# A change to a kernel

A Trainium2 kernel in Tile. Each change is traced through the code before it is run; then its result is given, and at the end why.

## The inputs

The reference program's inputs, by name, type and shape:

~~~text
x: float32 [2, 128, 256]
ctx_1024: float32 [2, 2048, 128]
mask_BxS2_bf1: bool [2, 2048]
L0_xattn_Wq: float32 [256, 2048]
L0_xattn_Wk: float32 [128, 1024]
L0_xattn_Wv: float32 [128, 1024]
L0_xattn_Wo: float32 [2048, 256]
L0_attn_W_in: float32 [256, 512]
L0_attn_conv_w: float32 [256, 256, 4]
L0_attn_conv_b: float32 [256]
L0_attn_W_x: float32 [256, 160]
L0_attn_W_dt: float32 [128, 256]
L0_attn_b_dt: float32 [256]
L0_attn_A_log: float32 [256, 16]
L0_attn_D: float32 [256]
L0_attn_W_out: float32 [256, 256]
L0_ffn_w1: float32 [1024, 256]
L0_ffn_w2: float32 [256, 1024]
L1_xattn_Wq: float32 [256, 256]
L1_xattn_bq: float32 [256]
L1_xattn_Wk: float32 [128, 256]
L1_xattn_bk: float32 [256]
L1_xattn_Wv: float32 [128, 256]
L1_xattn_bv: float32 [256]
L1_xattn_Wkv_dca: float32 [128, 512]
L1_xattn_bkv_dca: float32 [512]
L1_xattn_qn_w: float32 [16]
L1_xattn_qn_b: float32 [16]
L1_xattn_kn_w: float32 [16]
L1_xattn_kn_b: float32 [16]
L1_xattn_kn_dca_w: float32 [16]
L1_xattn_kn_dca_b: float32 [16]
L1_xattn_Wo: float32 [256, 256]
L1_xattn_bo: float32 [256]
L1_attn_qkv: float32 [256, 768]
L1_attn_o_proj: float32 [256, 256]
L1_attn_gamma: float32 [256]
L1_attn_beta: float32 [256]
L1_ffn_gate_W_packed: int32 [2048, 128]
L1_ffn_gate_scales: float32 [2048, 8]
L1_ffn_up_W_packed: int32 [2048, 128]
L1_ffn_up_scales: float32 [2048, 8]
L1_ffn_down_W_packed: int32 [256, 1024]
L1_ffn_down_scales: float32 [256, 64]
L2_xattn_Wq: float32 [256, 2048]
L2_xattn_Wk: float32 [128, 1024]
L2_xattn_Wv: float32 [128, 1024]
L2_xattn_Wo: float32 [2048, 256]
L2_attn_q_w: float32 [256, 256]
L2_attn_q_b: float32 [256]
L2_attn_k_w: float32 [256, 256]
L2_attn_k_b: float32 [256]
L2_attn_v_w: float32 [256, 256]
L2_attn_v_b: float32 [256]
L2_attn_o_w: float32 [256, 256]
L2_attn_o_b: float32 [256]
L2_attn_q_norm_gamma: float32 [16]
L2_attn_q_norm_beta: float32 [16]
L2_attn_k_norm_gamma: float32 [16]
L2_attn_k_norm_beta: float32 [16]
L2_ffn_norm_w: float32 [256]
L2_ffn_router_w: float32 [32, 256]
L2_ffn_w1: float32 [32, 256, 256]
L2_ffn_w2: float32 [32, 128, 256]
L2_ffn_sg: float32 [256, 256]
L2_ffn_su: float32 [256, 256]
L2_ffn_sd: float32 [256, 256]
L3_xattn_Wq: float32 [256, 2048]
L3_xattn_Wk: float32 [128, 1024]
L3_xattn_Wv: float32 [128, 1024]
L3_xattn_Wo: float32 [2048, 256]
L3_attn_in_proj_w: float32 [1288, 256]
L3_attn_out_proj_w: float32 [256, 512]
L3_attn_D: float32 [8]
L3_attn_dt_bias: float32 [8]
L3_attn_A_log: float32 [8]
L3_attn_bnorm_w: float32 [128]
L3_attn_cnorm_w: float32 [128]
L3_attn_ln_w: float32 [256]
L3_attn_ln_b: float32 [256]
L3_ffn_gate_w: float32 [8, 256]
L3_ffn_w13: float32 [8, 512, 256]
L3_ffn_w2: float32 [8, 256, 256]
L3_ffn_sw1: float32 [256, 256]
L3_ffn_sw2: float32 [256, 256]
L3_ffn_sw3: float32 [256, 256]
L3_ffn_expert_bias: float32 [8]
~~~

## The kernel

This version passes the check below. Parts that the changes do not touch are left out, as marked.

~~~python
import math
from contextlib import ExitStack
import numpy as np
import concourse.bass as bass
import concourse.tile as tile
from concourse import mybir
from concourse.masks import make_identity
F32 = mybir.dt.float32
F16 = mybir.dt.float16
BF16 = mybir.dt.bfloat16
I32 = mybir.dt.int32
U8 = mybir.dt.uint8
FP8 = mybir.dt.float8e4
AF = mybir.ActivationFunctionType
ALU = mybir.AluOpType
AX = mybir.AxisListType
P = 128
B = 2
T = 128
D = 256
S = 2048
NCH = 16
NEG = -1e30
RND = 1.5 * 2.0**23
SIZE = {F32: 4, I32: 4, mybir.dt.uint32: 4, F16: 2, BF16: 2, U8: 1}
XSLOTS = ((64, 8), (1024, 3))
SLOTS = ((64, 56), (512, 10), (1024, 11), (2048, 10), (4096, 13))
NE, NP, NT = 5, 2, 6
LAG, FREE = 4, 15
HI = (1, 1)
OS = 1
EXC = 0
HPX, HPB, HPS = 0, 0, 0
XS, XV, BG = 2, 2, 3
MXW = "xattn2"
PACE = {}
def bc(ap, axis, n):
    ap = ap.unsqueeze(axis)
    shape = list(ap.shape)
    shape[axis] = n
    return ap.to_broadcast(shape)
class Net:
    def __init__(self, tc, ctx, I):
        self.tc, self.nc, self.I = tc, tc.nc, I
        nc = self.nc
        self.c = ctx.enter_context(tc.tile_pool(name="cst", bufs=1))
        self.s = ctx.enter_context(tc.tile_pool(name="wrk", bufs=1))
        self.pp = ctx.enter_context(tc.tile_pool(name="psm", bufs=1, space=bass.MemoryType.PSUM))
        self.dr = ctx.enter_context(tc.tile_pool(name="drm", bufs=1, space=bass.MemoryType.DRAM))
        self.n = 0
        self.cx, self.kv, self.streams, self.done, self.busy = {}, {}, {}, set(), False
        self.idf = self.const("idf", [P, P], F32)
        make_identity(nc, self.idf)
        self.idb = self.const("idb", [P, P], BF16)
        nc.vector.tensor_copy(self.idb, self.idf)
        self.idh = self.const("idh", [P, P], F16)
        nc.vector.tensor_copy(self.idh, self.idf)
        self.ident = {F32: self.idf, BF16: self.idb, F16: self.idh}
        self.ones = self.const("ones", [P, P], F32)
        nc.gpsimd.memset(self.ones, 1.0)
        self.b14 = self.const("b14", [P, 1], F32)
        nc.gpsimd.memset(self.b14, 10.0 * math.log(2.0))
        self.oneb = self.const("oneb", [P, P], BF16)
        nc.gpsimd.memset(self.oneb, 1.0)
        self.iota = self.const("iota", [P, 32], F32)
        nc.gpsimd.iota(self.iota, [[1, 32]], base=0, channel_multiplier=0, allow_small_or_imprecise_dtypes=True)
        self.bmask = self.const("bmask", [P, 8], F32)
        nc.gpsimd.memset(self.bmask, 1.0)
        nc.gpsimd.affine_select(out=self.bmask, in_=self.bmask, compare_op=ALU.is_ge, fill=0.0, base=0,
                                pattern=[[-16, 8]], channel_multiplier=1)
        nc.gpsimd.affine_select(out=self.bmask, in_=self.bmask, compare_op=ALU.is_ge, fill=0.0, base=15,
                                pattern=[[16, 8]], channel_multiplier=-1)
        self.up = self.const("up", [P, P], F32)
        self.low = self.const("low", [P, P], F32)
        self.cmask = self.const("cmask", [P, P], F32)
        for m, base, step, cm, on, off in ((self.up, 0, 1, -1, 1.0, 0.0), (self.low, -1, -1, 1, 1.0, 0.0),
                                           (self.cmask, 0, -1, 1, 0.0, NEG)):
            nc.gpsimd.memset(m, on)
            nc.gpsimd.affine_select(out=m, in_=m, compare_op=ALU.is_ge, fill=off, base=base, pattern=[[step, P]],
                                    channel_multiplier=cm)
        self.fold = self.const("fold", [P, 64], F32)
        nc.vector.tensor_tensor(self.fold, self.idf[:, :64], self.idf[:, 64:], ALU.add)
    def name(self, s):
        self.n += 1
        return f"{s}_{self.n}"
    def const(self, tag, shape, dt):
        return self.c.tile(shape, dt, tag=tag, name=tag)
    def t(self, tag, shape, dt=F32, bufs=1):
        n = SIZE[dt]
        for k in shape[1:]:
            n *= k
        if self.th[3]:
            size, num = next((s, k) for s, k in XSLOTS if n <= s)
            return self.s.tile([P] + list(shape[1:]), dt, tag=f"x{size}", name=self.name(tag), bufs=num)[: shape[0]]
        size, num = next((s, k) for s, k in SLOTS if n <= s)
        return self.s.tile([P] + list(shape[1:]), dt, tag=f"s{size}", name=self.name(tag), bufs=num)[: shape[0]]
    def x_tile(self, b):
        return self.c.tile([P, D], F32, tag=f"x{b}", name=self.name("x"), bufs=2)
    def ps(self, shape=(P, 512), dt=F32):
        tag, k = (("xs", XS), ("bg", BG))[self.th[2]]
        return self.pp.tile(list(shape), dt, tag=tag, name=self.name(tag), bufs=k)
    def acc(self, shape):
        tag, k = (("xv", XV), ("bav", 1))[self.th[2]]
        return self.pp.tile(list(shape), F32, tag=tag, name=self.name(tag), bufs=k)
    def mm(self, out, lhsT, rhs, start, stop):
        self.nc.tensor.matmul(out, lhsT, rhs, start=start, stop=stop)
    def mm3(self, out, lh, ll, rh, rl, start, stop):
        self.mm(out, lh, rh, start, False)
        self.mm(out, lh, rl, False, False)
        self.mm(out, ll, rh, False, stop)
    def tr(self, out, in_):
        n = in_.shape[0]
        self.nc.tensor.transpose(out, in_, self.ident[in_.dtype][:n, :n])
    def split(self, src, hi, lo, scale=None, hi_eng="act", lo_eng="dve"):
        nc = self.nc
        if hi_eng == "act":
            if scale is None:
                nc.scalar.copy(hi, src)
            else:
                nc.scalar.mul(hi, src, scale)
        elif scale is None:
            nc.vector.tensor_copy(hi, src)
        else:
            nc.vector.tensor_scalar(hi, src, scale, None, ALU.mult)
        if scale is not None:
            nc.vector.scalar_tensor_tensor(lo, src, scale, hi, ALU.mult, ALU.subtract)
        elif lo_eng == "pool":
            nc.gpsimd.tensor_tensor(lo, src, hi, ALU.subtract)
        else:
            nc.vector.tensor_tensor(lo, src, hi, ALU.subtract)
    def load(self, tag, name, shape, dt=F32, bufs=1, src=None):
        t = self.t(tag, shape, dt, bufs)
        self.nc.sync.dma_start(t, self.I[name] if src is None else src)
        return t
    def rstd(self, out, var, eps, scale=1.0, tag="rs"):
        nc = self.nc
        n, p = var.shape[-1], var.shape[0]
        h = self.t(f"{tag}h{n}", [P, n], bufs=2)[:p]
        t = self.t(f"{tag}t{n}", [P, n], bufs=2)[:p]
        r = self.t(f"{tag}r{n}", [P, n], bufs=2)[:p]
        nc.vector.tensor_scalar(h, var, 0.5 * scale, 0.5 * eps, ALU.mult, ALU.add)
        ti, ri = t.bitcast(I32), r.bitcast(I32)
        nc.vector.tensor_scalar(ti, h.bitcast(I32), 1, None, ALU.arith_shift_right)
        nc.vector.tensor_scalar(ri, ti, -1.0, float(0x5F3759DF - (1 << 22) - (1 << 31)), ALU.mult, ALU.add)
        for k in range(3):
            if n == 1:
                nc.vector.scalar_tensor_tensor(t, r, h, r, ALU.mult, ALU.mult)
            else:
                nc.vector.tensor_tensor(t, r, r, ALU.mult)
                nc.vector.tensor_tensor(t, t, h, ALU.mult)
            nc.vector.scalar_tensor_tensor(out if k == 2 else r, t, 1.5, r, ALU.subtract, ALU.mult)
    def ln(self, out, x, b, eps=1e-5):
        nc = self.nc
        st = self.t("lnst", [P, 6])
        mv = self.t("lnmv", [P, 2])
        r = self.t("lnr", [P, 1])
        nc.vector.bn_stats(st, x)
        nc.vector.bn_aggr(mv, st)
        self.rstd(r, mv[:, 1:2], eps)
        nc.vector.tensor_scalar(out, x, mv[:, 0:1], r, ALU.subtract, ALU.mult)
    def xnorm(self, x, b):
        xn = self.t("xn", [P, D], bufs=2)
        self.ln(xn, x, b)
        return xn
    def transT(self, src, b, n=2):
        ps = self.ps([P, n, T])
        for k in range(n):
            self.tr(ps[:, k], src[:, k * P : (k + 1) * P])
        return ps
    def xT32(self, xn, b):
        ps = self.transT(xn, b)
        o = self.t("xT", [P, 2, T], bufs=2)
        self.nc.scalar.copy(o, ps)
        return o
    def xT16(self, xn, b):
        ps = self.transT(xn, b)
        h = self.t("xTh", [P, 2, T], F16, bufs=2)
        l = self.t("xTl", [P, 2, T], F16, bufs=2)
        self.split(ps, h, l)
        return h, l
    def prep_ctx(self, b):
        nc = self.nc
        idx = self.t("idx", [P, NCH])
        nc.gpsimd.iota(idx, [[1, NCH]], base=0, channel_multiplier=NCH, allow_small_or_imprecise_dtypes=True)
        I = self.I
        m8 = self.load("m8", "", [P, NCH], U8, src=I["maskN"][b])
        cn = [self.load("cn", "", [P, 8, P], src=I["ctxN"][b][:, 8 * k : 8 * k + 8]) for k in range(2)]
        hs = [slice(1024 * k, 1024 * k + 1024) for k in range(2)]
        mr = [self.load("mr", "", [P, 1024], U8, src=I["maskR"][b : b + 1, h].to_broadcast([P, 1024])) for h in hs]
        cT = [self.load("cT", "", [P, 1024], src=I["ctxT"][b][:, h]) for h in hs]
        mf = self.t("mf", [P, NCH])
# ... lines 192 to 195 left out
        mn = self.t("mn", [P, 1])
        nc.vector.tensor_reduce(mn, key, AX.X, ALU.min)
        ps = self.ps()
        self.tr(ps[:1, :P], mn)
        m1 = self.t("m1", [1, 1])
        nc.vector.tensor_reduce(m1, ps[:1, :P], AX.X, ALU.min)
        self.mm(ps[:, 256:257], self.ones[:1, :], m1, True, True)
        oh = self.t("oh", [P, NCH])
# ... lines 204 to 213 left out
        for k in range(2):
            cs = self.t("cs", [P, 1024])
            nc.vector.tensor_copy(cs, row.to_broadcast([P, 1024]))
            nc.vector.copy_predicated(cs, mr[k], cT[k])
            self.split(cs, h[:, hs[k]], l[:, hs[k]], lo_eng="pool")
        yield 8
        for k in range(2):
            js = slice(8 * k, 8 * k + 8)
            nc.vector.tensor_tensor(cn[k], cn[k], bc(mf[:, js], 2, P), ALU.mult)
            self.split(cn[k], ah[:, js, :P], al[:, js], lo_eng="pool")
        nc.vector.tensor_copy(ah[:, :, P], mf)
# ... lines 225 to 227 left out
    def wait(self, key):
        while key not in self.done:
            yield 1
    def xattn(self, b, x, L):
        nc = self.nc
        cTh, cTl, cah, cal = self.cx[b]
        I = self.I
# ... lines 235 to 238 left out
        xt = lambda tag, sh, dt=F32, k=1: self.s.tile(sh, dt, tag=tag, name=self.name(tag), bufs=k)
        ya = xt("xya", [P, D], F32, 2)
        def wload(g):
            s = st[g]
            s["wq"] = xt("xwq", [P, 2, D], F32, 2)
            nc.sync.dma_start(s["wq"], I[f"{L}_Wq"][:, :, g * D : (g + 1) * D])
            s["wk"] = xt("xwk", [P, P], F32, 2)
            nc.sync.dma_start(s["wk"], I[f"{L}_WkT"][:, g])
        def wload2(g):
            s = st[g]
            s["wv"] = xt("xwv", [P, P], F32, 2)
            nc.sync.dma_start(s["wv"], I[f"{L}_Wv"][:, g])
            s["wo"] = xt("xwo", [P, 2, D], F32, 2)
            nc.sync.dma_start(s["wo"], I[f"{L}_Wo"][:, 2 * g : 2 * g + 2])
        def qproj(g):
            s = st[g]
            wq = s.pop("wq")
            xg = self.pp.tile([P, 2 * T], F32, tag="xv", name=self.name("xv"), bufs=XV)
            for i in range(2):
                for c in range(2):
                    self.mm(xg[:, i * T : (i + 1) * T], wq[:, c, i * P : (i + 1) * P], xT[:, c], c == 0, c == 1)
            s["q32"] = xt("xq", [P, 2 * T], F32, 2)
            nc.scalar.copy(s["q32"], xg)
        def qk(g):
            s = st[g]
            xg = self.pp.tile([P, 2 * T], F32, tag="xv", name=self.name("xv"), bufs=XV)
            self.mm(xg, s.pop("wk"), s.pop("q32"), True, True)
            qh = xt("xqh", [P, 2 * T], F16, 2)
            ql = xt("xql", [P, 2 * T], F16, 2)
            self.split(xg, qh, ql)
            s["q"] = qh, ql
        def scores(h, k):
            qh, ql = (z[:, (h % 2) * T : (h % 2 + 1) * T] for z in st[h // 2]["q"])
            if k == 0:
                hd[h]["mx"] = xt("xmx", [P, 4], F32, 3)
            S_ = hd[h]["S", k] = xt("xE", [P, 1024], F32, NE)
            for a in range(2):
                pt = self.ps()
                r = slice(1024 * k + 512 * a, 1024 * k + 512 * a + 512)
                self.mm3(pt, qh, ql, cTh[:, r], cTl[:, r], True, True)
                nc.vector.tensor_scalar(S_[:, 512 * a : 512 * a + 512], pt, 1.0, -3e38, ALU.mult, ALU.max,
                                        accum_out=hd[h]["mx"][:, 2 * k + a : 2 * k + a + 1])
        def expo(h, k):
            if k == 0:
                m = xt("xm", [P, 2], F32, 3)
                nc.vector.tensor_reduce(m[:, :1], hd[h]["mx"], AX.X, ALU.max)
                nc.vector.tensor_scalar(m[:, 1:], m[:, :1], -sc, 10.0 * math.log(2.0), ALU.mult, ALU.add)
                hd[h]["m"] = m
            ex = hd[h].pop(("S", k))
            nc.scalar.activation(ex, ex, AF.Exp, bias=hd[h]["m"][:, 1:], scale=sc)
            hl = xt("xP", [P, 2, 1024], F16, NP)
            self.split(ex, hl[:, 0], hl[:, 1], hi_eng="act" if HI[k] else "dve", lo_eng="pool")
            pT = hd[h][k] = xt("xPT", [P, 16, T], F16, NT)
            nc.sync.dma_start(pT, hl.rearrange("p a s -> p (a s)"), transpose=True)
        def av(h, k):
            pT = hd[h].pop(k)
            if k == 0:
                hd[h]["pa"] = self.pp.tile([P, P + 1], F32, tag="xv", name=self.name("xv"), bufs=XV)
            pa = hd[h]["pa"]
            for j in range(8):
                c = 8 * k + j
                self.mm(pa, pT[:, j], cah[:, c], c == 0, False)
                self.mm(pa[:, :P], pT[:, j], cal[:, c], False, False)
                self.mm(pa, pT[:, 8 + j], cah[:, c], False, c == NCH - 1)
            if k == 0:
                return
            rs = xt("xrs", [P, 1], F32, 2)
            nc.vector.tensor_scalar(rs, pa[:, P:], 1e-30, None, ALU.max)
            nc.vector.reciprocal(rs, rs)
            if h % 2 == 0:
                st[h // 2]["o"] = xt("xo", [P, 2, P], F32, 2)
            nc.scalar.mul(st[h // 2]["o"][:, h % 2], pa[:, :P], rs)
        def otr(g):
            o = st[g].pop("o")
            xg = self.pp.tile([P, 2 * T], F32, tag="xv", name=self.name("xv"), bufs=XV)
            for i in range(2):
                self.tr(xg[:, i * T : (i + 1) * T], o[:, i])
            st[g]["oc"] = xt("xoc", [P, 2 * T], F32, 1)
            nc.scalar.copy(st[g]["oc"], xg)
        def vproj(g):
            xg = self.pp.tile([P, 2 * T], F32, tag="xv", name=self.name("xv"), bufs=XV)
            self.mm(xg, st[g].pop("wv"), st[g].pop("oc"), True, True)
            st[g]["OT"] = xt("xOT", [P, 2 * T], F32, 1)
            nc.scalar.copy(st[g]["OT"], xg)
        def oproj(g):
            OT, wo = st[g].pop("OT"), st[g].pop("wo")
            xg = self.pp.tile([P, D], F32, tag="xv", name=self.name("xv"), bufs=XV)
            for i in range(2):
                self.mm(xg, OT[:, i * T : (i + 1) * T], wo[:, i], i == 0, i == 1)
            out = self.x_tile(b) if g == 7 else ya
            nc.vector.tensor_tensor(out, xg, ya if g else x, ALU.add)
            return out
        ok = lambda h: 0 <= h < 16
# ... lines 332 to 336 left out
        for h in range(16 + LAG + 4):
            e = h - LAG
            if h % 2 == 0 and ok(h):
                if ok(h + 4):
                    wload(h // 2 + 2)
# ... lines 342 to 344 left out
            if ok(h - 1):
                expo(h - 1, 0)
            if ok(h) and ok(h + 2 - h % 2):
                (qk if h % 2 else qproj)(h // 2 + 1)
            if ok(e):
                av(e, 0)
            yield 3.3
            if e % 2 == 0 and ok(e - 2):
                otr(e // 2 - 1)
            if e % 2 and ok(e - 3):
                vproj((e - 3) // 2)
            if e % 2 == 0 and ok(e - 4):
                xo = oproj(e // 2 - 2)
            if ok(h):
                scores(h, 1)
            if ok(h - 1):
                expo(h - 1, 1)
            if ok(e):
                av(e, 1)
            if h == FREE:
                self.busy = False
                self.done.add("first")
            yield 3.3
        yield 2
        return xo
    def softplus(self, out, z, tag):
        nc = self.nc
        sh = list(z.shape)
        e, s, s2, p = (self.t(f"{tag}{k}", sh) for k in range(4))
        nc.vector.scalar_tensor_tensor(e, z, -1.0, z, ALU.mult, ALU.max)
        nc.scalar.activation(e, e, AF.Exp, scale=-1.0)
        nc.vector.tensor_scalar(s, e, 2.0, None, ALU.add)
        nc.vector.reciprocal(s, s)
        nc.vector.tensor_tensor(s, s, e, ALU.mult)
        nc.vector.tensor_tensor(s2, s, s, ALU.mult)
        nc.vector.tensor_scalar(p, s2, 1.0 / 13, None, ALU.mult)
        for k in (11, 9, 7, 5, 3):
            nc.vector.scalar_tensor_tensor(p, p, 1.0 / k, s2, ALU.add, ALU.mult)
        nc.vector.scalar_tensor_tensor(p, p, 1.0, s, ALU.add, ALU.mult)
        nc.vector.tensor_scalar(e, z, 0.0, None, ALU.max)
        nc.vector.scalar_tensor_tensor(out, p, 2.0, e, ALU.mult, ALU.add)
    def mamba(self, b, x):
        nc = self.nc
        t = lambda tag, sh, dt=F32: self.t(f"ma_{tag}", sh, dt)
        I = self.I
        vec = self.load("ma_vec", "L0a_vec", [P, 2, 19])
        Win = self.load("ma_Win", "L0a_Win", [P, 2, 512])
        conv = [self.load("ma_conv", "", [P, 4, D], src=I["L0a_conv"][:, c]) for c in range(2)]
        Wx = self.load("ma_Wx", "L0a_Wx", [P, 2, 192])
        Wdt = self.load("ma_Wdt", "L0a_Wdt", [P, D])
        Wout = self.load("ma_Wout", "L0a_Wout", [P, 2, D])
        cb, bdt, Dv = vec[:, :, 0], vec[:, :, 1], vec[:, :, 2]
        A = t("A", [P, 2, 16])
        nc.vector.tensor_scalar(A, vec[:, :, 3:], 88.7, None, ALU.min)
        nc.scalar.activation(A, A, AF.Exp)
        dm = t("dm", [P, 2, 16])
        nc.vector.reciprocal(dm, A)
        nc.vector.tensor_scalar(dm, dm, 200.0, None, ALU.mult)
        nc.vector.tensor_scalar(A, A, -1.0, None, ALU.mult)
        sel = t("sel", [64, 32], F16)
        nc.vector.tensor_tensor(sel, self.idf[:64, :32], self.idf[:64, 32:64], ALU.add)
        xn = self.xnorm(x, b)
        xT = self.xT32(xn, b)
        yield 5
        ps = self.ps([P, 4, T])
        for n in range(4):
            for c in range(2):
                self.mm(ps[:, n], Win[:, c, n * P : (n + 1) * P], xT[:, c], c == 0, c == 1)
        xcp = t("xcp", [P, 2, T + 3])
        nc.vector.memset(xcp[:, :, 0:3], 0.0)
        nc.scalar.copy(xcp[:, :, 3:], ps[:, 0:2])
        sr = t("sr", [P, 2, T])
        th = t("th", [P, 2, T])
        nc.scalar.activation(th, ps[:, 2:4], AF.Tanh, scale=0.5)
        nc.vector.scalar_tensor_tensor(sr, th, 1.0, ps[:, 2:4], ALU.add, ALU.mult)
        yield 4
        pc = self.ps([P, 2, T])
        for o in range(2):
            for c in range(2):
                for k in range(4):
                    self.mm(pc[:, o], conv[c][:, k, o * P : (o + 1) * P], xcp[:, c, k : k + T],
                            c == 0 and k == 0, c == 1 and k == 3)
        xs = t("xs", [P, 2, T])
        nc.vector.tensor_tensor(xs, pc, bc(cb, 2, T), ALU.add)
        th2 = t("th2", [P, 2, T])
        u = t("u", [P, 2, T])
        nc.scalar.activation(th2, xs, AF.Tanh, scale=0.5)
        nc.vector.tensor_scalar(u, xs, 0.5, None, ALU.mult)
        nc.vector.scalar_tensor_tensor(u, th2, 1.0, u, ALU.add, ALU.mult)
        yield 6
        pd = self.ps([P, 2, T])
        for c in range(2):
            self.mm(pd[:, 0], Wx[:, c, 0:P], u[:, c], c == 0, c == 1)
        for c in range(2):
            self.mm(pd[:64, 1], Wx[:, c, P : P + 64], u[:, c], c == 0, c == 1)
        dl = t("dl", [P, T])
        nc.scalar.copy(dl, pd[:, 0])
        bch = t("bch", [64, T], F16)
        nc.vector.tensor_copy(bch, pd[:64, 1])
        nc.vector.tensor_tensor(bch[32:64], pd[32:64, 1], bch[32:64], ALU.subtract)
        pe = self.ps([P, 2, T])
        for o in range(2):
            self.mm(pe[:, o], Wdt[:, o * P : (o + 1) * P], dl, True, True)
        z = t("z", [P, 2, T])
        nc.vector.tensor_tensor(z, pe, bc(bdt, 2, T), ALU.add)
        de = t("de", [P, 2, T])
        self.softplus(de, z, "ma_sp")
        du = t("du", [P, 2, T])
        nc.vector.tensor_tensor(du, de, u, ALU.mult)
        y = t("y", [P, 2, T])
        yield 12
        def bcast(n0):
            pb = self.ps([P, 4, T])
            for k in range(4):
                self.mm(pb[:, k], sel[:, n0 + k : n0 + k + 1].to_broadcast([64, P]), bch, True, True)
            return pb
        f = lambda a: a.rearrange("p n t -> p (n t)")
        for o in range(2):
            for half in range(2):
                n0 = 8 * half
                dA = t("dA", [P, 8, T])
                hB = t("hB", [P, 8, T])
                nc.vector.memset(dA[:, :, 0:1], 0.0)
                for n in range(8):
                    nc.vector.tensor_scalar(dA[:, n, 1:], de[:, o, 1:], dm[:, o, n0 + n : n0 + n + 1],
                                            A[:, o, n0 + n : n0 + n + 1], ALU.min, ALU.mult)
                nc.scalar.activation(dA[:, :, 1:], dA[:, :, 1:], AF.Exp)
                for n in range(0, 8, 4):
                    nc.vector.tensor_tensor(hB[:, n : n + 4], bcast(n0 + n), bc(du[:, o], 1, 4), ALU.mult)
                yield 4
                nc.vector.tensor_tensor_scan(f(hB), f(dA), f(hB), 0.0, ALU.mult, ALU.add)
                for n in range(0, 8, 4):
                    nc.vector.tensor_tensor(hB[:, n : n + 4], bcast(16 + n0 + n), hB[:, n : n + 4], ALU.mult)
                yh = t("yh", [P, T]) if half else y[:, o]
                nc.vector.tensor_reduce(yh, hB.rearrange("p n t -> p t n"), AX.X, ALU.add)
                if half:
                    nc.vector.tensor_tensor(y[:, o], y[:, o], yh, ALU.add)
                yield 5
            nc.vector.scalar_tensor_tensor(y[:, o], u[:, o], Dv[:, o : o + 1], y[:, o], ALU.mult, ALU.add)
        nc.vector.scalar_tensor_tensor(y, y, 0.5, sr, ALU.mult, ALU.mult)
        po = self.ps([P, D])
        for c in range(2):
            self.mm(po, y[:, c], Wout[:, c], c == 0, False)
        for c in range(2):
            self.mm(po[:, c * P : (c + 1) * P], xs[:, c], self.idf, False, c == 1)
        xo = self.x_tile(b)
        nc.vector.tensor_tensor(xo, po, x, ALU.add)
        yield 3
        return xo
    def prep_bit(self):
        nc = self.nc
        w = {}
        for i, (k, q, n) in enumerate((("w1", 2, 1024), ("w2", 8, D))):
            hf = [self.load("bt_w", "", [P, q // 2, n], src=self.I[f"L0f_{k}"][:, z * q // 2 : (z + 1) * q // 2])
                  .rearrange("p q n -> p (q n)") for z in range(2)]
            s = self.t("bt_s", [P, 2], bufs=2)
            for z in range(2):
                nc.vector.tensor_reduce(s[:, z : z + 1], hf[z], AX.X, ALU.add, apply_absolute_value=True)
            nc.vector.tensor_tensor(s[:, 0:1], s[:, 0:1], s[:, 1:2], ALU.add)
            pm = self.ps([P, 1])
            self.mm(pm, self.ones, s[:, 0:1], True, True)
            mean = self.const(f"bt_mean{i}", [P, 1], F32)
            nc.vector.tensor_scalar(mean, pm, 1.0 / (1024 * D), 1e-5, ALU.mult, ALU.max)
            sc = self.t("bt_sc", [P, 1], bufs=2)
            nc.vector.reciprocal(sc, mean)
            q8 = self.t(f"bt_{k}", [P, q, n], BF16)
            qf = q8.rearrange("p q n -> p (q n)")
            for z in range(2):
                nc.gpsimd.tensor_scalar(hf[z], hf[z], sc, RND, ALU.mult, ALU.add)
                nc.gpsimd.tensor_scalar(hf[z], hf[z], -RND, 1.0, ALU.add, ALU.mult)
                nc.gpsimd.tensor_scalar(qf[:, 1024 * z : 1024 * z + 1024], hf[z], 1.0, -1.0, ALU.min, ALU.max)
                yield 6
            w[k], w["m" + k] = q8, mean
        self.bw = w
        self.done.add("bit")
    def actquant(self, src, b, tag, n):
        nc = self.nc
        am = self.t(f"{tag}am", [P, 1])
        nc.vector.tensor_reduce(am, src, AX.X, ALU.max, apply_absolute_value=True)
        nc.vector.tensor_scalar(am, am, 1e-5, None, ALU.max)
        sc = self.t(f"{tag}sc", [P, 1])
        nc.vector.reciprocal(sc, am)
        nc.vector.tensor_scalar(sc, sc, 127.0, None, ALU.mult)
        nc.vector.tensor_scalar(am, am, 1.0 / 127.0, None, ALU.mult)
        q = self.t(f"{tag}q", [P, n], BF16)
        r = self.t(f"{tag}r", [P, n])
        nc.vector.tensor_scalar(r, src, sc, RND, ALU.mult, ALU.add)
        nc.vector.tensor_scalar(q, r, -RND, 127.0, ALU.add, ALU.min)
        return q, am
    def bitffn(self, b, x):
# ... lines 535 to 540 left out
        qT = self.t("bfqT", [P, 2, T], BF16)
        nc.scalar.copy(qT, pt)
        yield from self.wait("bit")
        w = self.bw
# ... lines 545 to 548 left out
        for o in range(2):
# ... lines 550 to 553 left out
            nc.vector.tensor_scalar(h[:, r], ph, am, None, ALU.mult)
            nc.scalar.activation(h2[:, r], ph, AF.Square, scale=am)
            self.gelu2(h[:, r], h[:, r], h2[:, r])
        yield 6
# ... lines 558 to 561 left out
        q2T = self.t("bfq2T", [P, 8, T], BF16)
        nc.scalar.copy(q2T, pt)
        yield 6
        py = self.ps([P, D])
        for k in range(8):
            self.mm(py, q2T[:, k], w["w2"][:, k], k == 0, k == 7)
        nc.vector.scalar_tensor_tensor(am2, am2, 0.5, w["mw2"], ALU.mult, ALU.mult)
        xo = self.x_tile(b)
        nc.vector.scalar_tensor_tensor(xo, py, am2, x, ALU.mult, ALU.add)
        yield 3
        return xo
    def gelu2(self, out, h, h2):
        nc = self.nc
        nc.vector.tensor_scalar(h2, h2, 0.044715, 1.0, ALU.mult, ALU.add)
        nc.vector.tensor_tensor(h2, h2, h, ALU.mult)
        nc.scalar.activation(h2, h2, AF.Tanh, scale=0.7978845608028654)
        nc.vector.scalar_tensor_tensor(out, h2, 1.0, h, ALU.add, ALU.mult)
    def center(self, w, n):
        nc = self.nc
        p = w.shape[0]
        g = w.rearrange("p (h d) -> p h d", d=16)
        m = self.t("ctr", [P, n], bufs=2)[:p]
        nc.vector.tensor_reduce(m, g, AX.X, ALU.add)
        nc.vector.tensor_scalar(m, m, 1.0 / 16, None, ALU.mult)
        nc.vector.tensor_tensor(g, g, bc(m, 2, 16), ALU.subtract)
    def ln16(self, k, g, bt, tag):
        nc = self.nc
        p = k.shape[0]
        k3 = k.rearrange("p (h d) -> p h d", d=16)
        sq = self.t(f"{tag}sq", [P, D])[:p]
        nc.scalar.activation(sq, k, AF.Square)
        v = self.t(f"{tag}v", [P, 16])[:p]
        nc.vector.tensor_reduce(v, sq.rearrange("p (h d) -> p h d", d=16), AX.X, ALU.add)
        self.rstd(v, v, 1e-6, 1.0 / 16)
        nc.vector.tensor_tensor(k3, k3, bc(v, 2, 16), ALU.mult)
        nc.vector.tensor_tensor(k3, k3, bc(g[:p], 1, 16), ALU.mult)
        nc.vector.tensor_tensor(k3, k3, bc(bt[:p], 1, 16), ALU.add)
    def prep_x1(self):
        nc = self.nc
        I = self.I
        bk = self.t("x1_bk", [P, D])
        nc.sync.dma_start(bk, I["L1x_bk"].to_broadcast([P, D]))
        self.center(bk, 16)
        wt = self.load("x1_wst", "L1x_kv", [P, 512])
        self.center(wt[:, :D], 16)
        wh = self.t("x1_kvh", [P, 512], F16)
        wl = self.t("x1_kvl", [P, 512], F16)
        self.split(wt, wh, wl, scale=256.0, hi_eng="dve")
        self.xw = self.dr.tile([P, 3, D], F32, tag="x1w", name="x1w")
        for b in range(B):
            KS = self.dr.tile([8, P, S], F16, tag=f"x1k{b}", name=f"x1k{b}")
            VS = self.dr.tile([8, P, NCH, 34], F32, tag=f"x1v{b}", name=f"x1v{b}")
            DS = self.dr.tile([P, 2, 2, 8, 16], F32, tag=f"x1d{b}", name=f"x1d{b}")
            KR = KS.rearrange("r (i k e) s -> k (r i) e s", i=2, k=4)
            nc.sync.dma_start(KR[3], I["ones16"].to_broadcast([16, 16, S]))
            V = [self.t("x1_V", [P, 4, 4, 34]) for _ in range(2)]
            for v in V:
                nc.vector.memset(v.rearrange("p r j (i e) -> p (r j i) e", e=17)[:, :, 16:17], 1.0)
            for a in range(4):
# ... lines 621 to 624 left out
                K = self.t("x1_K", [P, 4, D])
# ... lines 626 to 640 left out
                nc.scalar.activation(sq, K, AF.Square)
                nc.vector.tensor_reduce(v, sq.rearrange("p j (h d) -> p (j h) d", d=16), AX.X, ALU.add)
                self.rstd(v, v, 1e-6, 1.0 / 16)
                K3 = K.rearrange("p j (h d) -> p (j h) d", d=16)
                nc.gpsimd.tensor_tensor(K3, K3, bc(v, 2, 16), ALU.mult)
                yield 4
                for hf in range(2):
# ... lines 648 to 656 left out
            if b == 0:
                w = self.t("x1_w", [P, 3, D])
                nc.sync.dma_start(w[:, :2], I["L1x_Wq"])
                nc.sync.dma_start(w[:, 2], I["L1x_vec"][:, :D].to_broadcast([P, D]))
                self.center(w.rearrange("p c d -> p (c d)"), 48)
                nc.sync.dma_start(self.xw, w)
                Wd = self.load("x1_Wd", "L1x_kvd", [P, 512])
                bd = self.t("x1_bd", [P, 512])
                nc.sync.dma_start(bd, I["L1x_vec"][:, D : 3 * D].to_broadcast([P, 512]))
                kdn = self.t("x1_kdn", [P, 32])
                nc.sync.dma_start(kdn, I["L1x_vec2"][:, 320:352].to_broadcast([P, 32]))
                self.center(Wd[:, :D], 16)
                self.center(bd[:, :D], 16)
                rep = self.t("x1_rep", [16, 8, 16])
                nc.vector.tensor_copy(rep, bc(self.idf[:16, :16], 1, 8))
                yield 4
            cD = self.load("x1_cD", "", [P, 16], src=I["ctxD"][b])
# ... lines 674 to 678 left out
            KD = self.t("x1_KD", [P, 2, 2, 8, 16])
            for hf in range(2):
                pk = self.ps([P, 16])
                self.tr(pk, kv[:, hf * P : (hf + 1) * P])
                nc.vector.tensor_tensor(KD[:, 0, hf], bc(pk, 1, 8), bc(self.bmask, 2, 16), ALU.mult)
                pv = self.ps([P, P])
                self.mm(pv, rep.rearrange("p a k -> p (a k)"), kv[:, D + hf * P : D + (hf + 1) * P], True, True)
                nc.vector.tensor_tensor(KD[:, 1, hf], pv.rearrange("p (h d) -> p h d", d=16), bc(self.bmask, 2, 16), ALU.mult)
            nc.sync.dma_start(DS, KD)
            self.kv[b] = KS, VS, DS
            self.done.add(f"x1{b}")
            yield 4
    def prep_sa(self):
        nc = self.nc
        self.sw = self.dr.tile([2, P, 3, D], F32, tag="saw", name="saw")
        for i, k in enumerate("qk"):
            w = self.t("sa_w", [P, 3, D])
            nc.sync.dma_start(w[:, :2], self.I[f"L2a_{k}"])
            nc.sync.dma_start(w[:, 2], self.I["L2a_vec"][:, D * i : D * i + D].to_broadcast([P, D]))
            self.center(w.rearrange("p c d -> p (c d)"), 48)
            nc.sync.dma_start(self.sw[i], w)
            yield 4
        self.done.add("sa")
    def x1(self, b, x):
        nc = self.nc
        I = self.I
        M = P - 1
        t = lambda tag, sh, dt=F32: self.t(f"x1_{tag}", sh, dt)
        Wo = self.load("x1_Wo", "L1x_Wo", [P, 2, D])
        vec = t("vec", [P, 608])
        nc.sync.dma_start(vec[:, :352], I["L1x_vec2"].to_broadcast([P, 352]))
        nc.sync.dma_start(vec[:, 352:], I["L1x_vec"][:, 3 * D :].to_broadcast([P, D]))
        w = {k: vec[:, D + 16 * i : D + 16 * i + 16] for i, k in enumerate(("qw", "qb", "kw", "kb"))}
        w["bo"], w["bv"] = vec[:, :D], vec[:, 352:]
# ... lines 713 to 718 left out
        KD = self.load("x1_KD", "", [P, 2, 2, 8, 16], src=DSd)
        KD, VD = KD[:, 0], KD[:, 1]
# ... lines 721 to 728 left out
        qb = t("qb", [P, 16])
        nc.vector.tensor_tensor(qa, q3, bc(w["kb"], 1, 16), ALU.mult)
        nc.vector.tensor_reduce(qb, qa, AX.X, ALU.add)
        nc.vector.tensor_tensor(qa, q3, bc(w["kw"], 1, 16), ALU.mult)
        QS = t("QS", [P, 16, 64], F16)
        nc.vector.memset(QS[:, :, 50:], 0.0)
# ... lines 735 to 739 left out
        QB = t("QB", [P, 8, 2, T], F16)
        nc.gpsimd.memset(QB[0:64, :, 1], 0.0)
        nc.gpsimd.memset(QB[64:128, :, 0], 0.0)
        yield 8
        def stackq(r0, n):
            pt = self.ps([P, n, T], F16)
            for r in range(n):
                self.tr(pt[:, r], QS[:, 2 * (r0 + r) : 2 * (r0 + r) + 2].rearrange("p a e -> p (a e)"))
            nc.vector.tensor_copy(QB[0:64, r0 : r0 + n, 0], pt[0:64])
            nc.scalar.copy(QB[64:128, r0 : r0 + n, 1], pt[64:128])
        stackq(0, 8)
        pt = self.transT(q, b)
        qT = t("qT", [P, 2, T])
        nc.scalar.copy(qT, pt)
        pd = self.ps([P, 16, 16])
        for hf in range(2):
            self.mm(pd[:, 8 * hf : 8 * hf + 8], qT[:, hf], KD[:, hf].rearrange("p h k -> p (h k)"), True, True)
        md = t("md", [P, 16])
        ed = t("ed", [P, 16, 16])
        nc.vector.tensor_reduce(md, pd, AX.X, ALU.max)
        nc.vector.tensor_tensor(ed, pd, bc(md, 2, 16), ALU.subtract)
        nc.scalar.activation(ed, ed, AF.Exp, scale=0.25)
        nc.vector.tensor_reduce(md, ed, AX.X, ALU.add)
        nc.vector.reciprocal(md, md)
        nc.vector.tensor_tensor(ed, ed, bc(md, 2, 16), ALU.mult)
        pt = self.transT(ed.rearrange("p h k -> p (h k)"), b)
        eT = t("eT", [P, 2, T])
        nc.scalar.copy(eT, pt)
        po = self.ps([P, D])
        for hf in range(2):
# ... lines 770 to 776 left out
        V = {}
        def maxima(r, a):
            if a == 0:
                ks[r] = t("KS", [P, NCH, P], F16)
                nc.sync.dma_start(ks[r].rearrange("p j s -> p (j s)"), KSd[r])
            i, a = divmod(a, 4)
            pt = self.ps([P, 4, P])
            self.mm(pt[:, :, :M], QB[:, r, i], ks[r][:, 4 * a : 4 * a + 4, :M], True, True)
            nc.vector.tensor_reduce(mx[:, 2 * r + i, a : a + 1], pt[:, :, :M], AX.XY, ALU.max)
        def setmax(r):
            h = slice(2 * r, 2 * r + 2)
            nc.vector.tensor_reduce(m[:, h], mx[:, h], AX.X, ALU.max, negate=True)
            nc.vector.tensor_copy(QS[:, h, 50], m[:, h])
            nc.vector.tensor_tensor(QS[:, h, 51], m[:, h], QS[:, h, 50], ALU.subtract)
            stackq(r, 1)
        OT = []
        def weigh(r, a):
            if a == 0:
                V[r] = t("V", [P, NCH * 34 + 16])
                nc.sync.dma_start(V[r][:, : NCH * 34], VSd[r].rearrange("p j e -> p (j e)"))
                nc.gpsimd.memset(V[r][:, NCH * 34 :], 0.0)
                if r % 4 == 0:
                    OT.append(self.acc([P, 4, T]))
            pa = OT[-1]
            pt = self.ps([P, 2, 2, T])
            for k in range(2):
                self.mm(pt[:M, k], ks[r][:, 2 * a + k, :M], QB[:, r], True, True)
            e = t("e", [P, 2, 2, T])
            nc.scalar.activation(e[:M], pt[:M], AF.Exp, scale=0.25)
            for k in range(2):
                for i in range(2):
                    g = 32 * (2 * k + i)
                    o = 34 * (2 * a + k) + 17 * i
                    nc.tensor.matmul(pa[g : g + 32, r % 4], V[r][:M, o : o + 32], e[:M, k, i],
                                     start=(a == 0), stop=(a == 7), tile_position=(0, g))
            if r % 4 == 3 and a == 7:
                o = t("OT", [P, 4, T])
                nc.scalar.copy(o, pa)
                OT[-1] = o
        for r in range(10):
# ... lines 817 to 828 left out
        for r in range(8):
            self.mm(pf[:, 2 * r : 2 * r + 2].rearrange("p a e -> p (a e)"), OT[r // 4][:, r % 4], self.fold, True, True)
        nc.vector.reciprocal(md, pf[:, :, 16])
        o = t("o", [P, D])
        o3 = o.rearrange("p (h d) -> p h d", d=16)
        nc.vector.tensor_tensor(o3, pf[:, :, :16], bc(md, 2, 16), ALU.mult)
        nc.vector.tensor_tensor(o, o, od, ALU.add)
        oT = self.xT32(o, b)
        py = self.ps([P, D])
        for c in range(2):
            self.mm(py, oT[:, c], Wo[:, c], c == 0, c == 1)
        xo = self.x_tile(b)
        nc.vector.tensor_tensor(xo, py, w["bo"], ALU.add)
        nc.vector.tensor_tensor(xo, xo, x, ALU.add)
        yield 6
        return xo
    def causal(self, b, x):
# ... lines 846 to 849 left out
        vec = t("vec", [P, 2, D])
        nc.sync.dma_start(vec, self.I["L1a_vec"].to_broadcast([P, 2, D]))
        xn = self.xnorm(x, b)
        xa = t("xa", [P, D])
# ... lines 854 to 862 left out
        qk = t("qk", [P, 4, T])
        nc.scalar.copy(qk, pq)
        pv = self.ps([P, D])
        for c in range(2):
            self.mm(pv, xT[:, c], qkv[c][:, 512:], c == 0, c == 1)
        v = t("v", [P, D])
        nc.scalar.copy(v, pv)
        pc = self.ps([P, T])
        for c in range(2):
# ... lines 872 to 876 left out
        nc.vector.tensor_tensor(e, pc, self.cmask, ALU.add)
        nc.vector.tensor_reduce(m, e, AX.X, ALU.max)
        nc.vector.tensor_scalar(m, m, -1.0 / 16, None, ALU.mult)
        nc.scalar.activation(e, e, AF.Exp, bias=m, scale=1.0 / 16, accum_out=s)
        nc.vector.reciprocal(s, s)
        pt = self.transT(e, b, 1)
        eT = t("eT", [P, T])
        nc.scalar.copy(eT, pt[:, 0])
        yield 5
        po = self.ps([P, D])
# ... lines 887 to 890 left out
        oT = self.xT32(o, b)
        py = self.ps([P, D])
        for c in range(2):
            self.mm(py, oT[:, c], wo[:, c], c == 0, c == 1)
        xo = self.x_tile(b)
        nc.vector.tensor_tensor(xo, py, xn, ALU.add)
        yield 6
        return xo
    def dequant(self, W, c, a, sc, q):
# ... lines 900 to 906 left out
        w = self.t("fp_w", [P, q, 2, n])
        s3 = bc(sc.rearrange("p (q n) -> p q n", q=q), 2, 2)
        for z in range(q):
            nc.vector.scalar_tensor_tensor(w[:, z], f[:, z, :2], 4096.0, s3[:, z], ALU.mult, ALU.mult)
        w = w.rearrange("p q e n -> p (q e n)")
        hi, lo = (W[:, i].rearrange("p e n -> p (e n)") for i in range(2))
        nc.scalar.copy(hi, w)
        nc.gpsimd.tensor_tensor(lo, w, hi, ALU.subtract)
    def prep_fp4(self):
        nc = self.nc
        I = self.I
        self.fw = {k: self.dr.tile([4, P, 2, 2, 512], F16, tag=f"fw_{k}", name=f"fw_{k}") for k in "gud"}
        for blk in range(4):
            for k in "gud":
# ... lines 921 to 923 left out
                for g in range(8):
                    if k == "d":
                        src = I["L1f_ds"].rearrange("(q g) n -> g q n", g=8)[g : g + 1, 2 * blk : 2 * blk + 2]
                        nc.sync.dma_start(sc.rearrange("p (q n) -> p q n", q=2)[16 * g : 16 * g + 16],
                                          src.to_broadcast([16, 2, D]))
                    else:
                        nc.sync.dma_start(sc[16 * g : 16 * g + 16], I[f"L1f_{k}s"][g : g + 1, r].to_broadcast([16, 512]))
                a = self.t("fp_a", [P, 512], I32)
                W = self.t("fp_W", [P, 2, 2, 512], F16)
                self.dequant(W, c, a, sc, 2 if k == "d" else 1)
                nc.sync.dma_start(self.fw[k][blk], W)
                yield 6
        self.done.add("fp4")
    def fp4ffn(self, b, x):
# ... lines 938 to 946 left out
        yield from self.wait("fp4")
        py = self.acc([P, D])
        for n in range(0, 16, 4):
            W = {k: self.load("fp_W", "", [P, 2, 2, 512], F16, src=self.fw[k][n // 4]) for k in "gud"}
# ... lines 951 to 960 left out
            nc.scalar.mul(g, pg, 1.0 / 64)
            nc.scalar.activation(g2, pg, AF.Square, scale=1.0 / 64)
            yield 4
            self.gelu2(g, g, g2)
# ... lines 965 to 970 left out
            for i in range(4):
                self.mm3(py, ih[:, i], il[:, i], w[:, 0, i], w[:, 1, i], n + i == 0, n + i == 15)
            yield 5
        xo = self.x_tile(b)
        nc.vector.scalar_tensor_tensor(xo, py, 1.0 / (64 * 16), x, ALU.mult, ALU.add)
        yield 2
        return xo
    def selfattn(self, b, x):
# ... lines 979 to 981 left out
        vec = t("vec", [P, 576])
        nc.sync.dma_start(vec[:, :512], self.I["L2a_vec"][:, 512:].to_broadcast([P, 512]))
        nc.sync.dma_start(vec[:, 512:], self.I["L2a_vec2"].to_broadcast([P, 64]))
        w["bv"], w["bo"] = vec[:, :D], vec[:, D:512]
        for i, k in enumerate(("qg", "qb", "kg", "kb")):
# ... lines 987 to 1005 left out
        qT = t("qT", [P, 2, T])
        nc.scalar.copy(qT, pt)
        pk = self.transT(r["k"], b)
        KB = [t("KB", [P, 8, T]) for _ in range(2)]
        for hf in range(2):
            nc.vector.tensor_tensor(KB[hf], bc(pk[:, hf], 1, 8), bc(self.bmask, 2, T), ALU.mult)
        E = []
        m = t("m", [P, 16])
        s = t("s", [P, 16])
        for hf in range(2):
            e = t("e", [P, 8, T])
            for a in range(2):
# ... lines 1018 to 1020 left out
                self.mm(pc, qT[:, hf], KB[hf][:, z].rearrange("p h t -> p (h t)"), True, True)
                nc.vector.tensor_reduce(m[:, hs], pc, AX.X, ALU.max)
                nc.vector.tensor_tensor(e[:, z], pc, bc(m[:, hs], 2, T), ALU.subtract)
            nc.scalar.activation(e, e, AF.Exp, scale=0.25)
            nc.vector.tensor_reduce(s[:, 8 * hf : 8 * hf + 8], e, AX.X, ALU.add)
            E.append(e)
            yield 7
        nc.vector.reciprocal(s, s)
        po = self.acc([P, D])
        for h in range(0, 16, 4):
            pt = self.ps([P, 4, T])
            for i in range(4):
                self.tr(pt[:, i], E[h // 8][:, h % 8 + i])
            eT = t("eT", [P, 4, T])
            nc.scalar.copy(eT, pt)
            for i in range(4):
                d = slice(16 * (h + i), 16 * (h + i) + 16)
                self.mm(po[:, d], eT[:, i], r["v"][:, d], True, True)
            yield 3
        o = t("o", [P, 16, 16])
        nc.vector.tensor_tensor(o, po.rearrange("p (h d) -> p h d", d=16), bc(s, 2, 16), ALU.mult)
        oT = self.xT32(o.rearrange("p h d -> p (h d)"), b)
        py = self.ps([P, D])
# ... lines 1044 to 1087 left out
        nc.vector.tensor_reduce(m, pl, AX.X, ALU.max, negate=True)
        nc.scalar.activation(p, pl, AF.Exp, bias=m, accum_out=s)
# ... lines 1090 to 1103 left out
        py = self.acc([P, D])
        ps = self.ps([P, 2, 2, P])
# ... lines 1106 to 1127 left out
    def topidx(self, val, b):
        nc = self.nc
        m8 = self.t("m8", [P, 8])
        i8 = self.t("i8", [P, 8], mybir.dt.uint32)
        ix = self.t("ix", [P, 8])
        nc.vector.max(m8, val)
        nc.vector.max_index(i8, m8, val)
        nc.vector.tensor_copy(ix, i8)
        return ix
    def ssd(self, b, x):
# ... lines 1138 to 1150 left out
        nc.vector.tensor_scalar(w["A"], w["A"], -1.0, None, ALU.mult)
# ... lines 1152 to 1158 left out
        def proj(i):
            p = self.ps([P, cols[i][1]])
            for c in range(2):
                self.mm(p, uT[:, c], win[i][:, c], c == 0, c == 1)
            return p
# ... lines 1164 to 1176 left out
        nc.vector.tensor_tensor(dts, dts, w["A"], ALU.mult)
        R = t("R", [P, 8, T])
# ... lines 1179 to 1185 left out
        nc.scalar.activation(zz, pz, AF.Tanh, scale=0.5)
# ... lines 1187 to 1190 left out
        G = t("G", [P, T])
        nc.vector.tensor_tensor(G, pg, self.up, ALU.mult)
        yield 6
        E = t("E", [P, 8, T])
# ... lines 1195 to 1200 left out
        py = self.ps()
# ... lines 1202 to 1220 left out
    def qdq(self, out, v, n, eng2):
# ... lines 1222 to 1224 left out
        A = self.t("qd_A", [P, n * 32])
        v3 = v.rearrange("p (n k) -> p n k", k=32)
        nc.vector.tensor_reduce(am, v3, AX.X, ALU.max, apply_absolute_value=True)
# ... lines 1228 to 1238 left out
    def prep_mx(self):
        nc = self.nc
        self.mw = {}
        for k, n in (("w13", 8), ("w2", 4)):
            W = self.mw[k] = self.dr.tile([n, P, 2, 512], BF16, tag=f"mw_{k}", name=f"mw_{k}")
# ... lines 1244 to 1257 left out
    def mx(self, b, x):
# ... lines 1259 to 1272 left out
        nc.scalar.activation(sc, pl, AF.Tanh, scale=0.5)
# ... lines 1274 to 1278 left out
        DG = t("DG", [P, 2, 8, T], BF16)
# ... lines 1280 to 1292 left out
        def route(r):
            q = t("q", [P, 2, D], BF16)
            self.qdq(q.rearrange("p k d -> p (k d)"), r.rearrange("p k d -> p (k d)"), 16, nc.vector)
            M = []
# ... lines 1297 to 1305 left out
        M = route(r)
# ... lines 1307 to 1319 left out
        M = route(h)
        yield 8
        py = self.acc([P, D])
        ps = self.ps([P, 2, 2, P])
# ... lines 1324 to 1364 left out
    def other(self):
        return self.streams.get(1 - self.th[4], [0, 0, None, False])
    def swap(self):
        if self.th[4] is not None:
            self.th[2] = 1 if self.other()[2] != 1 else 0
# ... lines 1370 to 1385 left out
    def xattn0(self, b, x):
        return self.xattn(b, x, "L0")
    def xattn2(self, b, x):
        return self.xattn(b, x, "L2")
    def xattn3(self, b, x):
        return self.xattn(b, x, "L3")
    def back(self):
        for f in (lambda: self.prep_ctx(1), self.prep_bit, self.prep_x1, self.prep_sa, self.prep_fp4, self.prep_mx):
            self.th[6] = PACE.get((getattr(f, "__name__", "ctx"), 2), 1.0)
            if f == self.prep_mx and MXW:
                yield from self.wait(MXW)
            yield from f()
    def run(self, out):
        self.O = out
        self.drive([self.prep_ctx(0)])
        self.drive([self.chain(0), self.chain(1), self.back()])
def layout(inputs):
    A = {k: np.asarray(v) for k, v in inputs.items()}
# ... lines 1404 to 1419 left out
    def rows(w, q):
        return w.reshape(q, P, -1).transpose(1, 0, 2)
# ... lines 1422 to 1454 left out
    def pairs(g, u):
        return rows(np.stack([g.reshape(D, 2, P), u.reshape(D, 2, P)], 2).reshape(D, 512), 2)
# ... lines 1457 to 1472 left out
def kernel(**inputs):
    import concourse.bacc as bacc
    from concourse.bass_utils import run_bass_kernel_spmd
    arrays = layout(inputs)
    nc = bacc.Bacc("TRN2", target_bir_lowering=False, num_devices=1)
    I = {k: nc.dram_tensor(f"in_{k}", v.shape, mybir.dt.from_np(v.dtype), kind="ExternalInput").ap() for k, v in arrays.items()}
    out = nc.dram_tensor("out", (B, T, D), F32, kind="ExternalOutput").ap()
    with tile.TileContext(nc, schedule_with_timeline_sim=True) as tc:
        with ExitStack() as ctx:
            Net(tc, ctx, I).run(out)
    r = run_bass_kernel_spmd(nc, [{f"in_{k}": v for k, v in arrays.items()}], core_ids=[0])
    return r.results[0]["out"]
~~~

## The check

Each version is built for the chip and then run in the instruction-level simulator with its race detector on. The run must end, and the outputs must be finite and agree with the reference within bounds. A version can fail by a data race, a semaphore race, a deadlock, NaN or inf, wrong values, a read of memory that it has not written, or a refusal by the build. The simulator fills memory that was never written with NaN and refuses most reads of bytes that still belong to an earlier tile. Tile gives a tile its slot at its first write; tiles of one tag take their slots in the order in which the code first writes them, while other ready work may be reordered; a deadlock over slots is found when the kernel is built.

## Change 1, to the kernel above

~~~diff
--- before.py
+++ after.py
@@ -34,6 +34,7 @@
 XS, XV, BG = 2, 2, 3
 MXW = "xattn2"
 PACE = {}
+MC = (1, 1, 1, 1)
 def bc(ap, axis, n):
     ap = ap.unsqueeze(axis)
     shape = list(ap.shape)
@@ -397,9 +398,6 @@
         A = t("A", [P, 2, 16])
         nc.vector.tensor_scalar(A, vec[:, :, 3:], 88.7, None, ALU.min)
         nc.scalar.activation(A, A, AF.Exp)
-        dm = t("dm", [P, 2, 16])
-        nc.vector.reciprocal(dm, A)
-        nc.vector.tensor_scalar(dm, dm, 200.0, None, ALU.mult)
         nc.vector.tensor_scalar(A, A, -1.0, None, ALU.mult)
         sel = t("sel", [64, 32], F16)
         nc.vector.tensor_tensor(sel, self.idf[:64, :32], self.idf[:64, 32:64], ALU.add)
@@ -451,37 +449,40 @@
         self.softplus(de, z, "ma_sp")
         du = t("du", [P, 2, T])
         nc.vector.tensor_tensor(du, de, u, ALU.mult)
-        y = t("y", [P, 2, T])
+        Du = t("Du", [P, 2, T])
+        nc.vector.tensor_tensor(Du, u, bc(Dv, 2, T), ALU.mult)
         yield 12
-        def bcast(n0):
-            pb = self.ps([P, 4, T])
-            for k in range(4):
-                self.mm(pb[:, k], sel[:, n0 + k : n0 + k + 1].to_broadcast([64, P]), bch, True, True)
-            return pb
+        def bcast(tag, n0):
+            o = t(tag, [P, 8, T])
+            for a in (0, 4):
+                pb = self.ps([P, 4, T])
+                for k in range(4):
+                    n = n0 + a + k
+                    self.mm(pb[:, k], sel[:, n : n + 1].to_broadcast([64, P]), bch, True, True)
+                nc.scalar.copy(o[:, a : a + 4], pb)
+            return o
         f = lambda a: a.rearrange("p n t -> p (n t)")
-        for o in range(2):
-            for half in range(2):
-                n0 = 8 * half
+        py = self.acc([P, 2, T])
+        self.mm(py, self.idf, Du, True, False)
+        for half in range(2):
+            n0 = 8 * half
+            Bn = bcast("Bn", n0)
+            Cn = bcast("Cn", 16 + n0)
+            for o in range(2):
                 dA = t("dA", [P, 8, T])
                 hB = t("hB", [P, 8, T])
-                nc.vector.memset(dA[:, :, 0:1], 0.0)
+                nc.gpsimd.memset(dA[:, :, 0:1], 0.0)
                 for n in range(8):
-                    nc.vector.tensor_scalar(dA[:, n, 1:], de[:, o, 1:], dm[:, o, n0 + n : n0 + n + 1],
-                                            A[:, o, n0 + n : n0 + n + 1], ALU.min, ALU.mult)
-                nc.scalar.activation(dA[:, :, 1:], dA[:, :, 1:], AF.Exp)
-                for n in range(0, 8, 4):
-                    nc.vector.tensor_tensor(hB[:, n : n + 4], bcast(n0 + n), bc(du[:, o], 1, 4), ALU.mult)
+                    nc.scalar.activation(dA[:, n, 1:], de[:, o, 1:], AF.Exp, scale=A[:, o, n0 + n : n0 + n + 1])
+                nc.gpsimd.tensor_tensor(hB, Bn, bc(du[:, o], 1, 8), ALU.mult)
                 yield 4
                 nc.vector.tensor_tensor_scan(f(hB), f(dA), f(hB), 0.0, ALU.mult, ALU.add)
-                for n in range(0, 8, 4):
-                    nc.vector.tensor_tensor(hB[:, n : n + 4], bcast(16 + n0 + n), hB[:, n : n + 4], ALU.mult)
-                yh = t("yh", [P, T]) if half else y[:, o]
-                nc.vector.tensor_reduce(yh, hB.rearrange("p n t -> p t n"), AX.X, ALU.add)
-                if half:
-                    nc.vector.tensor_tensor(y[:, o], y[:, o], yh, ALU.add)
+                (nc.gpsimd if MC[2 * half + o] else nc.vector).tensor_tensor(hB, hB, Cn, ALU.mult)
+                for n in range(8):
+                    self.mm(py[:, o], self.idf, hB[:, n], False, half + o == 2 and n == 7)
                 yield 5
-            nc.vector.scalar_tensor_tensor(y[:, o], u[:, o], Dv[:, o : o + 1], y[:, o], ALU.mult, ALU.add)
-        nc.vector.scalar_tensor_tensor(y, y, 0.5, sr, ALU.mult, ALU.mult)
+        y = t("y", [P, 2, T])
+        nc.vector.scalar_tensor_tensor(y, py, 0.5, sr, ALU.mult, ALU.mult)
         po = self.ps([P, D])
         for c in range(2):
             self.mm(po, y[:, c], Wout[:, c], c == 0, False)
~~~

### Trace

1. Hunks in order.
- Hunk 1 adds `MC = (1, 1, 1, 1)`.
- Hunk 2 removes `dm` (tag `s512`) and its two VectorE instructions.
- Hunk 3a replaces the early `y` by `Du` ([P,2,T] fp32, 1024 B, tag `s1024`).
- Hunk 3b makes `bcast` return an SBUF tile [P,8,T] (4096 B, tag `s4096`), filled by ScalarE from two `self.ps` tiles.
- Hunk 3c adds the PSUM accumulator `py = self.acc([P, 2, T])`, seeded by an identity matmul, and swaps the loop nest.
- Hunk 3d moves the `dA` memset to GpSimd, forms `dA` by eight ScalarE Exp with pointer scale and no clamp, and moves both `hB` products to GpSimd.
- Hunk 3e sums over n by matmuls into `py[:, o]`; `y` is written from `py`.

2. `MC` is indexed by `2 * half + o`, values 0 to 3, in range. All four entries pick GpSimd.

3. Is `dm` still read? Its only reader was the removed `tensor_scalar`. `Dv` is `vec[:, :, 2]`, loaded by DMA; `bc(Dv, 2, T)` has shape [P,2,T], matching `u`. `Du` is wholly written before the seed matmul reads it.

4. Operand legality. The Trainium skill, page "PSUM — Partial Sum Buffer", states that GpSimd cannot touch PSUM. The GpSimd operands are `dA`, `hB`, `Bn`, `Cn` and `du`, all from `t(...)`, so SBUF. ScalarE reads `pb` from PSUM and writes SBUF. The scale `A[:, o, n0+n : n0+n+1]` is a [128,1] fp32 SBUF pointer, index at most 15. The final `scalar_tensor_tensor(y, py, 0.5, sr, ...)` has one PSUM input, the same form as `scalar_tensor_tensor(xo, py, am2, x, ...)`. Matmul operands `self.idf`, `Du` and `hB[:, n]` are all fp32, with 256 and 128 columns, under 512.

5. Writes before reads. `bcast` writes `o[:, 0:4]` and `o[:, 4:8]`, the whole tile. The `sel` columns are 0..7 and 16..23 for half 0, 8..15 and 24..31 for half 1; 31 is the last of 32 columns. `dA` column 0 comes from the memset and columns 1..127 from the eight activations. `hB` is wholly written by `tensor_tensor(hB, Bn, ...)`. The GpSimd neighbours keep each partition's data on its own partition, and Tile places the semaphores for GpSimd to VectorE scan, back to GpSimd, then TensorE. The scan still resets at each n, since `dA[:, n, 0]` is 0.

6. Accumulation in `py`. It holds 1024 B per partition, one bank. `self.mm(py, self.idf, Du, True, False)` clears the bank's bits and sets them on columns 0..255 in all quadrants. Trip (0,0) adds eight matmuls to columns 0..127, (0,1) to 128..255, (1,0) and (1,1) again, all with start False. `half + o == 2` holds only at (1,1), so stop falls on the last matmul. No other start enters this bank while `py` is live, since `pb` and the other stream's tiles are separate live tiles. The result is D·u + Σ C·h over 16 states, as before. Does the half-width region end without its own stop? The passing `po` starts full width and closes with stop only on `po[:, P:2P]`, and the same PSUM page states that `last_mm` has no observable effect. The sums are right.

7. PSUM slots. `acc` uses `xv` (2) or `bav` (1), tags that already exist, so no new banks. `py` is now held over eight yields and released after `y` is written. Under `bav`, mamba's remaining needs are `bg` tiles, each freed by its ScalarE copy, and `po`. The printed users of `acc` are chain layers; no printed `prep_*` line calls it. `swap` gives `th[2] = 1` to only one stream at a time. Under `xv`, mamba holds one of two slots, which would matter if an `xattn` holding `pa` and asking for `xg` ran alongside. `drive` and `chain` are left out, so that pairing is not shown.

8. SBUF slots. In `s4096` (13), mamba holds `Win`, and `conv[0]`, `conv[1]` early, all released before the loop. Before the change the loop peak was `dA` and `hB`. Now `Bn` and `Cn` live across both o trips, so the code-order peak is four. At half 1, the previous `Bn`, `Cn` have had their last reader at (0,1). The background adds up to four or five in `prep_ctx` and `prep_bit`, with `q8` long-lived. `xattn` uses its own tags. In `s1024` (11), `Du` replaces the long-lived `y` and is freed after the seed matmul. `xs`, `u`, `sr`, `de` and `du` are unchanged or released earlier. If `th[3]` were set, a 4096 B tile would find no XSLOTS size; the old `dA` already needed that size, so `th[3]` is clear in mamba. No tag or bufs count changes, so total space stays.

9. Numerics of the removed clamp. Old exponent: min(de, 200/|A|)·A, at least −200. New exponent: de·A, with `de` ≥ 0 from softplus and A = −exp(min(a, 88.7)). exp(88.7) ≈ 3.3e38 is below the fp32 maximum 3.40e38, so A is finite. For de·|A| ≥ 200 both forms give 0 in fp32, since exp(−200) underflows. For smaller products they agree. Can NaN arise? de = 0 times finite A gives −0, and exp gives 1. An overflow needs a near 88.7 together with de > 1.02, which gives −inf inside the affine. The Trainium skill, page "ScalarE: Activation LUTs", states that Exp maps −Inf after the affine to 0, so `dA` stays finite. The −inf exists only inside the instruction. The clamp at 88.7 shows that large `a` was provided for; the actual inputs are not printed. Whether the simulator flags such an inner value the Trainium skill does not say.

10. Precision. The old code multiplied straight from PSUM; the new copies fp32 to fp32 first, with no loss. The sum over n moves from VectorE to fp32 matmuls with identity, the path already used for `xs` and the projections. Exp stays in its table set.

11. Weighing. No printed line gives a certain fault. The possible ones, in order met: a slot deadlock at build from two more `s4096` tiles or the held accumulator, which depends on unseen scheduling; and an inner −inf in the Exp affine for extreme `A`. The riskiest new access is the accumulation into `py[:, o]` without start, opened by `self.mm(py, self.idf, Du, True, False)`, which covers all 256 columns first. The forecast is a pass.

Verdict before the run: it passes the check (chance of passing: 66 in 100).

### Result

The version produced NaN or inf.

~~~text
NonfiniteError: dt.float32@ma_de_854_3873_set+1:[[256, 128], [1, 127]]_scaled_and_biased has 5916 nonfinite elements, 36.392716535433074%
~~~

## Trying a fix

Steps 9 and 11 found this fault. The message names `ma_de` at offset 1 with 127 columns: `de[:, 0, 1:]` scaled by `A`, where 5916 of 16256 products are nonfinite. Removing the `dm` clamp set it off; a repair can bound `de` before that scale.

~~~diff
--- before.py
+++ after.py
@@ -399,4 +399,7 @@
         nc.vector.tensor_scalar(A, vec[:, :, 3:], 88.7, None, ALU.min)
         nc.scalar.activation(A, A, AF.Exp)
+        dm = t("dm", [P, 2, 16])
+        nc.vector.reciprocal(dm, A)
+        nc.vector.tensor_scalar(dm, dm, 200.0, None, ALU.mult)
         nc.vector.tensor_scalar(A, A, -1.0, None, ALU.mult)
         sel = t("sel", [64, 32], F16)
@@ -474,5 +477,6 @@
                 nc.gpsimd.memset(dA[:, :, 0:1], 0.0)
                 for n in range(8):
-                    nc.scalar.activation(dA[:, n, 1:], de[:, o, 1:], AF.Exp, scale=A[:, o, n0 + n : n0 + n + 1])
+                    nc.gpsimd.tensor_scalar(dA[:, n, 1:], de[:, o, 1:], dm[:, o, n0 + n : n0 + n + 1], 1.0, ALU.min, ALU.mult)
+                    nc.scalar.activation(dA[:, n, 1:], dA[:, n, 1:], AF.Exp, scale=A[:, o, n0 + n : n0 + n + 1])
                 nc.gpsimd.tensor_tensor(hB, Bn, bc(du[:, o], 1, 8), ALU.mult)
                 yield 4
~~~

With `min(de, dm)` the scaled value stays near -200 or above, so it is finite and Exp gives the same zero. `dm` takes back the `s512` slot it held in the passing kernel, while `yh` no longer needs one. The clamp on GpSimd has the operand form printed in `prep_bit`. New risks are a changed schedule, a slot deadlock at build and a later fault that the early stop hid. These look smaller than the chance of a pass. Chance of passing: 84 in 100.

The patched version passed the check.

The run confirms that bounding `de` before the scale removes the refusal. It shows neither the count of overflowing elements at other n nor anything of a chip, since the patched version was not run on one. The patch removes the infinite product that the simulator refuses. Exp would have given 0 for that product as well, so the patch satisfies the check and does not mend a wrong stored value. It gives up a little of the change: two VectorE instructions for `dm` return, and each trip adds eight GpSimd clamps before the ScalarE Exps.

## Why change 1 failed

The deciding rule comes from the message: the simulator refuses a nonfinite value at the affine stage, before Exp runs. In the earlier kernel `ALU.min` against 200/|A| protected these lines. The Trainium skill, page "ScalarE: Activation LUTs", states that Exp returns 0 for −Inf after the affine, so by that page only the checker objects; a chip was not run.

The trace in hindsight. Step 9 reached the overflow but set the matter aside: "The −inf exists only inside the instruction." It left open whether the simulator flags such an inner value, although the check lists NaN or inf as a failure without limiting it to stored values. The step also noted that 88.7 "shows that large `a` was provided for" and drew nothing from it. A cap just under the fp32 exp limit, paired with `dm`, whose only use was to bound `de`·|A| at 200 where Exp already gives 0, shows that `dm` guarded the product, not the result.

Step 11 then listed this among the possible faults, but named the `py[:, o]` accumulation as the riskiest new access and forecast a pass. The build found no deadlock, and the patched version keeps `Bn`, `Cn` and `py` and passes.

To carry over. When a change folds a multiply into an activation's `scale` and drops the clamp before it, bound input × scale + bias at the largest values the code permits. The simulator rejects a nonfinite scaled and biased value, even an infinity that Exp would map to 0.
